# A change to a kernel

A Trainium2 kernel in raw Bass. Each change is traced through the code before it is run; then its result is given, and at the end why.

## The reference

~~~python
import numpy as np
import jax
import jax.numpy as jnp
def _softmax(x, axis=-1):
    return jax.nn.softmax(x, axis=axis)
def _gelu(x):
    return jax.nn.gelu(x, approximate=True)
def _silu(x):
    return jax.nn.silu(x)
def _sigmoid(x):
    return jax.nn.sigmoid(x)
def _layernorm(x, axis=-1, eps=1e-05):
    m = jnp.mean(x, axis=axis, keepdims=True)
    v = jnp.var(x, axis=axis, keepdims=True)
    return (x - m) / jnp.sqrt(v + eps)
def _scatter_add(tgt, idx, src, axis=0):
    return tgt.at[idx].add(src)
def _segment_sum(src, seg, n):
    return jax.ops.segment_sum(src, seg, n)
kernel_name = 'mk_cond_seq_d1_seqx_r2_1c7d14'
def setup_inputs(seed: int=0):
    np.random.seed(seed)
    _w = jnp.asarray
    def _rec_inputs():
        import jax
        import jax.numpy as jnp
        _rk = jax.random.key(seed)
        x = -0.0003929 + 0.9999 * jax.random.normal(jax.random.fold_in(_rk, 1), (4, 1024, 512), jnp.float32)
        _lenS = 1024 - jax.random.randint(jax.random.fold_in(_rk, 7), (4,), 0, max(1, 1024 // 4) + 1, jnp.int32)
        _lenS2 = 1024 - jax.random.randint(jax.random.fold_in(_rk, 8), (4,), 0, max(1, 1024 // 4) + 1, jnp.int32)
        cond_1024 = 0.00782532 + 1.00527 * jax.random.normal(jax.random.fold_in(_rk, 11), (4, 512), jnp.float32)
        return (x, cond_1024)
    x, cond_1024 = _rec_inputs()
    def _L0_cond_setup():
        import jax, jax.numpy as jnp
        import numpy as np
        B, L, D, P = (8, 1024, 512, 128)
        def _ln(x):
            m = x.mean(-1, keepdims=True)
            v = x.var(-1, keepdims=True)
            return (x - m) * jax.lax.rsqrt(v + 1e-05)
        def _s5(u, Lam_re, Lam_im, B_re, B_im, C_re, C_im, D_diag, log_step):
            Lam = Lam_re + 1j * Lam_im
            dt = jnp.exp(log_step)
            Lam_bar = jnp.exp(Lam * dt)
            Bc = B_re + 1j * B_im
            B_bar = ((Lam_bar - 1.0) / Lam)[:, None] * Bc
            Bu = jnp.einsum('bld,pd->blp', u.astype(B_bar.dtype), B_bar)
            A = jnp.broadcast_to(Lam_bar, Bu.shape)
            def binop(e1, e2):
                a1, b1 = e1
                a2, b2 = e2
                return (a1 * a2, a2 * b1 + b2)
            _, xs = jax.lax.associative_scan(binop, (A, Bu), axis=1)
            Cc = C_re + 1j * C_im
            return 2.0 * jnp.einsum('blp,dp->bld', xs, Cc).real + D_diag * u
        key = jax.random.key(seed)
        ks = jax.random.split(key, 16)
        inp = {'y': jax.random.normal(ks[0], (B, L, D), jnp.float32), 't': jax.random.normal(ks[1], (B, D), jnp.float32), 'Wm': jax.random.normal(ks[2], (D, 6 * D), jnp.float32) * 0.02, 'bm': jax.random.normal(ks[3], (6 * D,), jnp.float32) * 0.02, 'Lam_re': -0.5 * jnp.ones((P,), jnp.float32), 'Lam_im': jnp.pi * jnp.arange(P, dtype=jnp.float32), 'B_re': jax.random.normal(ks[4], (P, D), jnp.float32) / np.sqrt(D), 'B_im': jax.random.normal(ks[5], (P, D), jnp.float32) / np.sqrt(D), 'C_re': jax.random.normal(ks[6], (D, P), jnp.float32) / np.sqrt(P), 'C_im': jax.random.normal(ks[7], (D, P), jnp.float32) / np.sqrt(P), 'D_diag': jax.random.normal(ks[8], (D,), jnp.float32), 'log_step': jax.random.uniform(ks[9], (P,), jnp.float32, np.log(0.001), np.log(0.1)), 'Wc': jax.random.normal(ks[10], (D, 2 * D), jnp.float32) * 0.02, 'bc': jax.random.normal(ks[11], (2 * D,), jnp.float32) * 0.02, 'W1': jax.random.normal(ks[12], (D, 4 * D), jnp.float32) / np.sqrt(D), 'b1': jnp.zeros((4 * D,), jnp.float32), 'W2': jax.random.normal(ks[13], (4 * D, D), jnp.float32) / np.sqrt(4 * D) * 0.1, 'b2': jnp.zeros((D,), jnp.float32)}
        return inp
    _L0_cond_all = _L0_cond_setup()
    _L0_cond_in = {k: v for k, v in _L0_cond_all.items() if k in ('Wm', 'bm', 'Lam_re', 'Lam_im', 'B_re', 'B_im', 'C_re', 'C_im', 'D_diag', 'log_step', 'Wc', 'bc', 'W1', 'b1', 'W2', 'b2')}
    del _L0_cond_all
    return {'x': x, 'cond_1024': cond_1024, 'L0_cond_Wm': _L0_cond_in['Wm'], 'L0_cond_bm': _L0_cond_in['bm'], 'L0_cond_Lam_re': _L0_cond_in['Lam_re'], 'L0_cond_Lam_im': _L0_cond_in['Lam_im'], 'L0_cond_B_re': _L0_cond_in['B_re'], 'L0_cond_B_im': _L0_cond_in['B_im'], 'L0_cond_C_re': _L0_cond_in['C_re'], 'L0_cond_C_im': _L0_cond_in['C_im'], 'L0_cond_D_diag': _L0_cond_in['D_diag'], 'L0_cond_log_step': _L0_cond_in['log_step'], 'L0_cond_Wc': _L0_cond_in['Wc'], 'L0_cond_bc': _L0_cond_in['bc'], 'L0_cond_W1': _L0_cond_in['W1'], 'L0_cond_b1': _L0_cond_in['b1'], 'L0_cond_W2': _L0_cond_in['W2'], 'L0_cond_b2': _L0_cond_in['b2']}
def reference(x, cond_1024, L0_cond_Wm, L0_cond_bm, L0_cond_Lam_re, L0_cond_Lam_im, L0_cond_B_re, L0_cond_B_im, L0_cond_C_re, L0_cond_C_im, L0_cond_D_diag, L0_cond_log_step, L0_cond_Wc, L0_cond_bc, L0_cond_W1, L0_cond_b1, L0_cond_W2, L0_cond_b2):
    import jax
    import jax.numpy as jnp
    def _L0_cond_ref(y, t, Wm, bm, Lam_re, Lam_im, B_re, B_im, C_re, C_im, D_diag, log_step, Wc, bc, W1, b1, W2, b2):
        import jax, jax.numpy as jnp
        import numpy as np
        B, L, D, P = (8, 1024, 512, 128)
        def _ln(x):
            m = x.mean(-1, keepdims=True)
            v = x.var(-1, keepdims=True)
            return (x - m) * jax.lax.rsqrt(v + 1e-05)
        def _s5(u, Lam_re, Lam_im, B_re, B_im, C_re, C_im, D_diag, log_step):
            Lam = Lam_re + 1j * Lam_im
            dt = jnp.exp(log_step)
            Lam_bar = jnp.exp(Lam * dt)
            Bc = B_re + 1j * B_im
            B_bar = ((Lam_bar - 1.0) / Lam)[:, None] * Bc
            Bu = jnp.einsum('bld,pd->blp', u.astype(B_bar.dtype), B_bar)
            A = jnp.broadcast_to(Lam_bar, Bu.shape)
            def binop(e1, e2):
                a1, b1 = e1
                a2, b2 = e2
                return (a1 * a2, a2 * b1 + b2)
            _, xs = jax.lax.associative_scan(binop, (A, Bu), axis=1)
            Cc = C_re + 1j * C_im
            return 2.0 * jnp.einsum('blp,dp->bld', xs, Cc).real + D_diag * u
        mod = t @ Wm + bm
        shift_a, scale_a, gate_a, shift_ff, scale_ff, gate_ff = jnp.split(mod, 6, axis=-1)
        y_mod = _ln(y) * (1 + scale_a[:, None]) + shift_a[:, None]
        a_y = _s5(y_mod, Lam_re, Lam_im, B_re, B_im, C_re, C_im, D_diag, log_step)
        y = y + gate_a[:, None] * a_y
        cond = t @ Wc + bc
        scale_c, shift_c = jnp.split(cond, 2, axis=-1)
        y_norm = _ln(y) * (1 + scale_c[:, None]) + shift_c[:, None]
        y_mod = y_norm * (1 + scale_ff[:, None]) + shift_ff[:, None]
        h = jax.nn.gelu(y_mod @ W1 + b1)
        ff_y = h @ W2 + b2
        return y + gate_ff[:, None] * ff_y
    x = _L0_cond_ref(x, cond_1024, L0_cond_Wm, L0_cond_bm, L0_cond_Lam_re, L0_cond_Lam_im, L0_cond_B_re, L0_cond_B_im, L0_cond_C_re, L0_cond_C_im, L0_cond_D_diag, L0_cond_log_step, L0_cond_Wc, L0_cond_bc, L0_cond_W1, L0_cond_b1, L0_cond_W2, L0_cond_b2)
    return x
_drawn_inputs = setup_inputs
def setup_inputs(seed=0):
    import zlib
    import numpy as np
    out = dict(_drawn_inputs(seed))
    spreads = {'L0_cond_Lam_re': (-0.5, 0.6), 'L0_cond_b1': (0.0, 2.0), 'L0_cond_b2': (0.0, 0.1)}
    factors = {'L0_cond_Wc': 3.112, 'L0_cond_bc': 64.0}
    for name, (base, spread) in spreads.items():
        noise = np.random.default_rng([zlib.crc32(name.encode()), seed]).standard_normal(out[name].shape)
        drawn = base * np.exp(spread * noise) if base else spread * noise
        out[name] = jnp.asarray(drawn.astype(out[name].dtype))
    for name, factor in factors.items():
        out[name] = (out[name] * factor).astype(out[name].dtype)
    return out
~~~

## The kernel

This version passes the check below. Parts that the changes do not touch are left out, as marked.

~~~python
from contextlib import ExitStack
import numpy as np
import concourse.bass as bass
from concourse import mybir
F32 = mybir.dt.float32
F32R = mybir.dt.float32r
I32 = mybir.dt.int32
ALU = mybir.AluOpType
ACT = mybir.ActivationFunctionType
P = 128
BATCH, LEN, D = 4, 1024, 512
STATES = 128
TOK = 512
PER_SEQ = LEN // TOK
BLOCKS = BATCH * PER_SEQ
KD = D // P
HID = 4 * D
FT = HID // P
GROUP = 4
GROUPS = FT // GROUP
LAG = 2
EPS = 1e-5
MODS = 8
FIRST_MODS = 3
A1, S1, GA, GD, A2, S2, GB, G2 = (KD * i for i in range(8))
PARAMS = 8 * KD
SM_BIAS, SM_B1, SM_B2, SM_D, SM_RE, SM_IM, SM_STEP = 0, MODS * KD, MODS * KD + FT, MODS * KD + FT + KD, \
    MODS * KD + FT + 2 * KD, MODS * KD + FT + 2 * KD + 1, MODS * KD + FT + 2 * KD + 2
SMALLS = SM_STEP + 1
COARSE, FINE = TOK // 32, 32
ANGLES = COARSE + FINE
ROUND = 1.5 * 2.0 ** 23
# ... lines 33 to 37 left out
        part = float(np.ldexp(np.round(np.ldexp(m, b)), int(e) - b))
# ... lines 39 to 41 left out
LN2_PARTS = f32_parts(np.log(2.0), [12])
TWO_PI_PARTS = f32_parts(2 * np.pi, [10, 10])
EXP_TERMS = [1.0 / float(np.prod(np.arange(1, k + 1))) for k in range(9)]
SIN_TERMS = [(-1.0) ** k / float(np.prod(np.arange(1, 2 * k + 2))) for k in range(7)]
COS_TERMS = [(-1.0) ** k / float(np.prod(np.arange(1, 2 * k + 1))) for k in range(8)]
RSQRT_GUESS = 0x5F3759DF
def build(nc, x_in, cond_in, small_in, mod_in, b_in, c_in, w1_in, w2_in, out):
    with ExitStack() as ctx:
        def sb(name, shape, dt=F32):
            return ctx.enter_context(nc.sbuf_tensor(name, shape, dt))
        def raw(name, shape):
            with nc.sbuf_tensor(name, shape, F32) as t:
                return t
        def sem(name):
            return ctx.enter_context(nc.semaphore(name))
        w1_raw = raw("w1_raw", [P, GROUPS, KD, TOK])
        w1_lo = sb("w1_lo", [P, GROUPS, KD, TOK], F32R)
        w1_hi = sb("w1_hi", [P, GROUPS, KD, TOK], F32R)
        mod_w = raw("mod_w", [P, MODS, KD, D])
# ... lines 61 to 63 left out
        b_raw = raw("b_raw", [P, KD, 2, STATES])
        b_lo = sb("b_lo", [P, KD, 2, STATES], F32R)
        b_hi = sb("b_hi", [P, KD, 2, STATES], F32R)
        c_raw = raw("c_raw", [P, 2, D])
        c_lo = sb("c_lo", [P, 2, D], F32R)
        c_hi = sb("c_hi", [P, 2, D], F32R)
        y = sb("y", [P, 2, KD, TOK])
        t = sb("t", [P, KD, TOK])
        u2_hi = sb("u2_hi", [P, KD, TOK], F32R)
        u2_lo = sb("u2_lo", [P, KD, TOK], F32R)
        s_hi = sb("s_hi", [P, 2, TOK], F32R)
        s_lo = sb("s_lo", [P, 2, TOK], F32R)
        h_hi = sb("h_hi", [P, 2, TOK], F32R)
        h_lo = sb("h_lo", [P, 2, TOK], F32R)
        q = sb("q", [P, 2, TOK])
        r = sb("r", [P, TOK])
        small = sb("small", [P, SMALLS])
        cond = sb("cond", [P, KD, BATCH])
# ... lines 82 to 86 left out
        out_c, out_s = sb("out_c", [P, TOK]), sb("out_s", [P, TOK])
        in_c, in_s = sb("in_c", [P, TOK]), sb("in_s", [P, TOK])
        state = sb("state", [P, 2])
        col = sb("col", [P, 24])
        coli = sb("coli", [P, 1], I32)
        ramp_i = sb("ramp_i", [P, ANGLES], I32)
        ang = sb("ang", [P, 6, ANGLES])
        acc = [ctx.enter_context(nc.psum_tensor(f"acc{m}", [P, TOK], F32)) for m in range(KD)]
        hid = [ctx.enter_context(nc.psum_tensor(f"hid{m}", [P, TOK], F32)) for m in range(2)]
        aux = [ctx.enter_context(nc.psum_tensor(f"aux{m}", [P, TOK], F32)) for m in range(2)]
        mod_ps = acc[0]
        small_in_sem, cond_in_sem = sem("small_loaded"), sem("cond_loaded")
        mod_loaded = [sem(f"mod_loaded{c}") for c in range(MODS)]
        b_loaded, c_loaded = sem("b_loaded"), sem("c_loaded")
        w1_loaded = [sem(f"w1_loaded{g}") for g in range(GROUPS)]
        w2_loaded = [sem(f"w2_loaded{g}") for g in range(GROUPS)]
        x_loaded = [[sem(f"x_loaded{s}_{k}") for k in range(KD)] for s in range(2)]
        y_stored = [sem(f"y_stored{k}") for k in range(KD)]
        mean_w_set = sem("mean_w_set")
        mods_done = sem("mods_done")
        b_hi_done, c_hi_done, w1_hi_done, w2_hi_done = (sem(f"{n}_hi_done") for n in ("b", "c", "w1", "w2"))
        b_split, c_split, w1_split, w2_split = (sem(f"{n}_split") for n in ("b", "c", "w1", "w2"))
        table_step = sem("table_step")
        tables_pool = sem("tables_pool")
        table_dve = sem("table_dve")
        params_step = sem("params_step")
        half_sum = sem("half_sum")
# ... lines 114 to 139 left out
        NEWTON_FIRST, NEWTON = 1 + 3, 1 + 3 * 3
        ROT = 14
# ... lines 142 to 146 left out
            block(BLOCKS - 1, 1)
        is_last = lambda n: isinstance(n, int) and n == BLOCKS - 1
        is_first = lambda n: isinstance(n, int) and n == 0
        block = ctx.enter_context(nc.Block())
        @block.sync
        def _(sp):
            sp.dma_start(small[:], small_in).then_inc(small_in_sem, 16)
            sp.dma_start(cond[:], cond_in).then_inc(cond_in_sem, 16)
            def load_x(n, s):
                for k in range(KD):
                    if not (isinstance(n, int) and n < 2):
                        sp.wait_ge(y_stored[k], n * 16 - 16)
                    sp.dma_start(y[:, s, k, :], x_in[n, :, k, :]).then_inc(x_loaded[s][k], 16)
            def load_mod(c):
                sp.dma_start(mod_w[:, c], mod_in[c]).then_inc(mod_loaded[c], 16)
            load_x(0, 0)
            for c in range(FIRST_MODS):
                load_mod(c)
            sp.dma_start(b_raw[:], b_in).then_inc(b_loaded, 16)
            sp.dma_start(c_raw[:], c_in).then_inc(c_loaded, 16)
            for g in range(GROUPS):
                sp.dma_start(w1_raw[:, g], w1_in[g]).then_inc(w1_loaded[g], 16)
            for c in range(FIRST_MODS, MODS):
                load_mod(c)
            load_x(1, 1)
            for g in range(GROUPS):
                sp.wait_ge(mods_done, g + 1)
                sp.dma_start(w2_raw[:, g * GROUP:(g + 1) * GROUP], w2_in[:, g * GROUP:(g + 1) * GROUP])\
                    .then_inc(w2_loaded[g], 16)
            def io(n, s):
                for k in range(KD):
                    sp.wait_ge(y_out, n * KD + k + 1)
                    sp.dma_start(out[n, :, k, :], y[:, s, k, :]).then_inc(y_stored[k], 16)
            io(0, 0)
            load_x(2, 0)
# ... lines 182 to 192 left out
        def _(pool):
            nc.gpsimd.memset(mean_w[:], 1.0 / D).then_inc(mean_w_set, 1)
            steps = [0]
            def then(ins):
                steps[0] += 1
                ins.then_inc(table_step, 1)
                pool.wait_ge(table_step, steps[0])
            def ts(o, a, s1, s2, op0=ALU.mult, op1=ALU.add):
                then(nc.gpsimd.tensor_scalar(o, a, s1, s2, op0, op1))
            def tt(o, a, b, op):
                then(nc.gpsimd.tensor_tensor(o, a, b, op))
# ... lines 204 to 207 left out
            j = ang[:, 0]
            then(nc.gpsimd.tensor_copy(j, ramp_i[:]))
            pool.wait_ge(small_in_sem, 16)
            def exp(o, a, k, f, p):
                ts(p, a, -87.0, 88.0, ALU.max, ALU.min)
                ts(k, p, float(np.float32(1 / np.log(2.0))), ROUND)
                ts(k, k, ROUND, None, ALU.subtract, ALU.bypass)
                for part in LN2_PARTS:
                    ts(f, k, -part, None, ALU.mult, ALU.bypass)
                    tt(p, p, f, ALU.add)
                ts(f, p, EXP_TERMS[8], EXP_TERMS[7])
                for term in EXP_TERMS[6::-1]:
                    ts(f, f, p, term)
                ts(k, k, 127.0, 2.0 ** 23, ALU.add, ALU.mult)
                then(nc.gpsimd.tensor_copy(coli[:], k))
                tt(o, f, coli[:].bitcast(F32), ALU.mult)
            dt_c, r_c, th = c(0), c(1), c(2)
            exp(dt_c, step, c(3), c(4), c(5))
            tt(c(6), re, dt_c, ALU.mult)
            exp(r_c, c(6), c(3), c(4), c(5))
            tt(th, im, dt_c, ALU.mult)
            ts(c(3), th, float(np.float32(1 / (2 * np.pi))), ROUND)
            ts(c(3), c(3), ROUND, None, ALU.subtract, ALU.bypass)
# ... lines 231 to 244 left out
            ts(half, turns, float(np.float32(np.pi)), None, ALU.mult, ALU.bypass)
            w, sn, cs = ang[:, 2], ang[:, 3], ang[:, 4]
            tt(w, half, half, ALU.mult)
            for o, terms in ((sn, SIN_TERMS), (cs, COS_TERMS)):
                ts(o, w, terms[-1], terms[-2])
                for term in terms[-3::-1]:
                    tt(o, o, w, ALU.mult)
                    ts(o, o, term, None, ALU.add, ALU.bypass)
            tt(sn, sn, half, ALU.mult)
            tt(cs, cs, sn, ALU.mult)
            tt(sn, sn, sn, ALU.mult)
            ts(ang[:, 1], cs, 2.0, None, ALU.mult, ALU.bypass)
            ts(ang[:, 2], sn, -2.0, 1.0)
            tt(c(7), re, re, ALU.mult)
            tt(c(8), im, im, ALU.mult)
            tt(c(7), c(7), c(8), ALU.add)
            nc.gpsimd.memset(c(9), 0.0).then_inc(tables_pool, 1)
            for g in range(GROUPS):
                part = slice(g * GROUP, (g + 1) * GROUP)
                pool.wait_ge(w2_hi_done, g + 1)
                nc.gpsimd.tensor_tensor(w2_lo[:, part], w2_raw[:, part], w2_hi[:, part].bitcast(F32),
                                        ALU.subtract).then_inc(w2_split, 1)
        @block.tensor
        def _(pe):
            def product(dst, w_hi, w_lo, v_hi, v_lo, first, last):
                nc.tensor.matmul(dst, w_hi, v_hi, start=first, stop=False)
                nc.tensor.matmul(dst, w_hi, v_lo, start=False, stop=False)
                return nc.tensor.matmul(dst, w_lo, v_hi, start=False, stop=last)
            def modulation(c):
                pe.wait_ge(mod_loaded[c], 16)
                for kk in range(KD):
                    o = mod_ps[:, (c * KD + kk) * BATCH:(c * KD + kk + 1) * BATCH]
                    for k in range(KD):
                        last = nc.tensor.matmul(o, mod_w[:, c, k, kk * P:(kk + 1) * P], cond[:, k, :],
                                                start=(k == 0), stop=(k == KD - 1))
                last.then_inc(mods_done, 1)
            def mean(m, ln):
                pe.wait_ge(chunk_sum, m * 2 + ln + 1)
                nc.tensor.matmul(aux[0][:], mean_w[:], r[:], start=True, stop=True).then_inc(mean_ready, 1)
            def variance(m, ln):
                pe.wait_ge(square_sum, m * 2 + ln + 1)
                nc.tensor.matmul(aux[1][:], mean_w[:], r[:], start=True, stop=True).then_inc(var_ready, 1)
            def b_product(m, k):
                pe.wait_ge(u1_lo_done, m * KD + k + 1)
# ... lines 289 to 317 left out
            def w2_product(n, f, half):
# ... lines 319 to 322 left out
                for m in range(half * KD // 2, (half + 1) * KD // 2):
# ... lines 324 to 328 left out
                    if f == FT - 1:
                        last.then_inc(acc_done, 1)
                if half == 1 and f < FT - 1:
                    last.then_inc(w2_done, 1)
            pe.wait_ge(mean_w_set, 1)
            mean(0, 0)
            pe.wait_ge(cond_in_sem, 16)
            for c in range(FIRST_MODS):
                modulation(c)
            variance(0, 0)
            pe.wait_ge(b_split, 1)
            for k in range(KD):
                b_product(0, k)
            for c in range(FIRST_MODS, MODS):
                modulation(c)
            pe.wait_ge(c_split, 1)
            for mm in range(KD):
                c_product(0, mm)
            mean(0, 1)
            variance(0, 1)
            def front(m, f, quarter):
                at = (f, quarter)
                if at == (2, 3):
                    mean(m, 0)
# ... lines 353 to 388 left out
        def _(act):
            def copy(o, a):
                return nc.scalar.activation(o, a, ACT.Copy)
            def squares(m, ln):
                for k, o in enumerate((q[:, 0, :], q[:, 1, :], r[:], aux[1][:])):
                    act.wait_ge(centered, m * 2 * KD + ln * KD + k + 1)
                    nc.scalar.activation(o, t[:, k, :], ACT.Square).then_inc(squared, 1)
# ... lines 396 to 399 left out
            def s5_input(m, chunks):
                for k in chunks:
                    modulate(m, 0, k, A1, S1)
                    act.wait_ge(modulated, m * 2 * KD + k + 1)
                    if k >= 2:
                        act.wait_ge(b_done, m * KD + k - 1)
                    copy(s_hi[:, k % 2, :], t[:, k, :]).then_inc(u1_hi_done, 1)
# ... lines 407 to 409 left out
            def bias_y(m, s):
                for k in range(KD):
                    act.wait_ge(centered, m * 2 * KD + KD + k + 1)
                    nc.scalar.activation(y[:, s, k, :], y[:, s, k, :], ACT.Identity,
                                         bias=front_par[:, GB + k:GB + k + 1]).then_inc(y_biased, 1)
            def ff_input(m):
                for k in range(KD):
                    modulate(m, 1, k, A2, S2)
# ... lines 418 to 427 left out
            def hidden_hi(n, f):
                act.wait_ge(gelu_done, n * FT + f + 1)
                if f >= 2:
                    act.wait_ge(w2_done, n * (FT - 1) + f - 1)
                elif not is_first(n):
                    if f == 0:
                        act.wait_ge(w2_done, n * (FT - 1))
                    else:
                        act.wait_ge(acc_done, n * KD)
                copy(h_hi[:, f % 2, :], hid[f % 2][:]).then_inc(h_hi_done, 1)
            act.wait_ge(b_loaded, 16)
            copy(b_hi[:], b_raw[:]).then_inc(b_hi_done, 1)
            squares(0, 0)
            act.wait_ge(c_loaded, 16)
            copy(c_hi[:], c_raw[:]).then_inc(c_hi_done, 1)
            act.wait_ge(params_step, 3)
            s5_input(0, range(KD))
            for g in range(GROUPS):
                act.wait_ge(w1_loaded[g], 16)
                copy(w1_hi[:, g], w1_raw[:, g]).then_inc(w1_hi_done, 1)
            for c in range(2):
                states_hi(0, c)
            squares(0, 1)
            bias_y(0, 0)
            ff_input(0)
            ff_input_hi(0)
            act.wait_ge(mods_done, MODS)
            for g in range(GROUPS):
                part = slice(g * GROUP, (g + 1) * GROUP)
                act.wait_ge(w2_loaded[g], 16)
                copy(w2_hi[:, part], w2_raw[:, part]).then_inc(w2_hi_done, 1)
            def feed_forward(n, s):
                m = n + 1
# ... lines 461 to 484 left out
        def _(dve):
            def tt(o, a, b, op):
                return nc.vector.tensor_tensor(o, a, b, op)
            def add(o, a, b):
                return tt(o, a, b, ALU.add)
            def sub(o, a, b):
                return tt(o, a, b, ALU.subtract)
            def mul(o, a, b):
                return tt(o, a, b, ALU.mult)
            def low(o, whole, hi):
                return sub(o, whole, hi.bitcast(F32))
            def feature_sum(m, s, ln):
                for h in range(2):
                    if ln == 0:
                        for k in (2 * h, 2 * h + 1):
                            dve.wait_ge(x_loaded[s][k], (m - s) * 8 + 16)
                    else:
                        dve.wait_ge(y_mid, m * KD + 2 * h + 2)
                    add(q[:, h, :], y[:, s, 2 * h, :], y[:, s, 2 * h + 1, :]).then_inc(half_sum, 1)
                dve.wait_ge(half_sum, m * 4 + ln * 2 + 2)
                add(r[:], q[:, 0, :], q[:, 1, :]).then_inc(chunk_sum, 1)
            def center(m, s, ln):
                dve.wait_ge(mean_ready, m * 2 + ln + 1)
                for k in range(KD):
                    sub(t[:, k, :], y[:, s, k, :], aux[0][:]).then_inc(centered, 1)
                dve.wait_ge(squared, m * 2 * KD + ln * KD + 2)
                add(q[:, 0, :], q[:, 0, :], q[:, 1, :]).then_inc(square_pair, 1)
                dve.wait_ge(squared, m * 2 * KD + ln * KD + KD)
                add(r[:], r[:], aux[1][:]).then_inc(square_pair, 1)
                dve.wait_ge(square_pair, m * 4 + ln * 2 + 2)
                nc.vector.scalar_tensor_tensor(r[:], r[:], EPS * KD, q[:, 0, :], ALU.add, ALU.add)\
                    .then_inc(square_sum, 1)
# ... lines 517 to 519 left out
                def then(ins):
                    at[0] = at[0] + 1
                    ins.then_inc(newton, 1)
                    dve.wait_ge(newton, at[0])
# ... lines 524 to 531 left out
            def normalize(m, ln):
                for k in range(KD):
                    mul(t[:, k, :], t[:, k, :], r[:]).then_inc(normed, 1)
# ... lines 535 to 594 left out
            def output(n, s):
                for k in range(KD):
                    dve.wait_ge(acc_done, n * KD + k + 1)
                    dve.wait_ge(y_biased, n * KD + k + 1)
                    nc.vector.scalar_tensor_tensor(y[:, s, k, :], acc[k][:], gate_now[:, k:k + 1], y[:, s, k, :],
                                                   ALU.mult, ALU.add).then_inc(y_out, 1)
            def modulation(c, o, extra=0.0):
                ps = mod_ps[:, c * KD * BATCH:(c + 1) * KD * BATCH].rearrange("p (k b) -> p k b", b=BATCH)
                bias = small[:, SM_BIAS + c * KD:SM_BIAS + (c + 1) * KD].unsqueeze(2).to_broadcast([P, KD, BATCH])
                return nc.vector.scalar_tensor_tensor(o, ps, extra, bias, ALU.add, ALU.add)
            def wide(i):
                return small[:, i:i + KD].unsqueeze(2).to_broadcast([P, KD, BATCH])
            def par(i):
                return params[:, :, i:i + KD].rearrange("p b k -> p k b")
            feature_sum(0, 0, 0)
            center(0, 0, 0)
            dve.wait_ge(b_hi_done, 1)
            low(b_lo[:], b_raw[:], b_hi[:]).then_inc(b_split, 1)
            rsqrt(0, 0, 0)
            rsqrt(0, 0, 1)
            normalize(0, 0)
            dve.wait_ge(c_hi_done, 1)
            low(c_lo[:], c_raw[:], c_hi[:]).then_inc(c_split, 1)
            dve.wait_ge(mods_done, FIRST_MODS)
            modulation(0, par(S1))
            modulation(1, par(A1), 1.0)
            modulation(2, par(GA)).then_inc(params_step, 1)
            dve.wait_ge(params_step, 1)
            mul(par(GD), par(GA), wide(SM_D)).then_inc(params_step, 1)
            dve.wait_ge(params_step, 2)
            nc.vector.tensor_copy(front_par[:, 0:A2], params[:, 0, 0:A2]).then_inc(params_step, 1)
            dve.wait_ge(params_step, 3)
            s5_input_lo(0, 0, range(KD))
            dve.wait_ge(tables_pool, 1)
            def grid(i, coarse):
                if coarse:
                    return ang[:, i, 0:COARSE].unsqueeze(2).to_broadcast([P, COARSE, FINE])
                return ang[:, i, COARSE:ANGLES].unsqueeze(1).to_broadcast([P, COARSE, FINE])
            def as_grid(o):
                return o.rearrange("p (a b) -> p a b", b=FINE)
            steps = [0]
            def then(ins):
                steps[0] += 1
                ins.then_inc(table_dve, 1)
                dve.wait_ge(table_dve, steps[0])
            def c(i):
                return col[:, i:i + 1]
            mul(as_grid(out_c[:]), grid(2, True), grid(2, False)).then_inc(table_dve, 1)
            mul(as_grid(in_c[:]), grid(1, True), grid(1, False)).then_inc(table_dve, 1)
            mul(as_grid(out_s[:]), grid(1, True), grid(2, False)).then_inc(table_dve, 1)
            mul(as_grid(in_s[:]), grid(2, True), grid(1, False)).then_inc(table_dve, 1)
            steps[0] = 4
            dve.wait_ge(table_dve, 4)
            then(sub(out_c[:], out_c[:], in_c[:]))
            then(add(out_s[:], out_s[:], in_s[:]))
            re, im = small[:, SM_RE:SM_RE + 1], small[:, SM_IM:SM_IM + 1]
            then(nc.vector.reciprocal(c(10), c(7)))
            then(nc.vector.tensor_scalar(c(11), out_c[:, 0:1], c(1), 1.0, ALU.mult, ALU.subtract))
            then(mul(c(12), out_s[:, 0:1], c(1)))
            then(mul(c(13), c(12), im))
            then(nc.vector.scalar_tensor_tensor(c(13), c(11), re, c(13), ALU.mult, ALU.add))
            then(mul(c(14), c(11), im))
            then(nc.vector.scalar_tensor_tensor(c(14), c(12), re, c(14), ALU.mult, ALU.subtract))
            then(nc.vector.tensor_scalar(c(15), c(13), c(10), 2.0, ALU.mult, ALU.mult))
            then(nc.vector.tensor_scalar(c(16), c(14), c(10), 2.0, ALU.mult, ALU.mult))
            then(nc.vector.tensor_scalar(in_c[:], out_s[:], c(16), None, ALU.mult))
            then(nc.vector.scalar_tensor_tensor(in_c[:], out_c[:], c(15), in_c[:], ALU.mult, ALU.add))
            then(nc.vector.tensor_scalar(in_s[:], out_s[:], c(15), None, ALU.mult))
            then(nc.vector.scalar_tensor_tensor(in_s[:], out_c[:], c(16), in_s[:], ALU.mult, ALU.subtract))
            rotate_in(0)
            recur(0, True)
            rotate_out(0)
            for k in range(KD):
                residual(0, 0, k)
            feature_sum(0, 0, 1)
            for g in range(GROUPS):
                dve.wait_ge(w1_hi_done, g + 1)
                low(w1_lo[:, g], w1_raw[:, g], w1_hi[:, g]).then_inc(w1_split, 1)
            dve.wait_ge(mods_done, MODS)
            f1, s0, sh = (scratch[:, i] for i in range(3))
            modulation(4, f1, 1.0)
            modulation(6, par(A2), 1.0)
            modulation(7, s0)
            modulation(3, sh)
            modulation(5, par(G2)).then_inc(params_step, 1)
            dve.wait_ge(params_step, 4)
            mul(par(A2), par(A2), f1)
            mul(s0, s0, f1)
            mul(par(GB), par(G2), wide(SM_B2)).then_inc(params_step, 1)
            dve.wait_ge(params_step, 5)
            add(par(S2), s0, sh).then_inc(params_step, 1)
            dve.wait_ge(params_step, 6)
            nc.vector.tensor_copy(front_par[:, A2:PARAMS], params[:, 0, A2:PARAMS])
            nc.vector.tensor_copy(gate_now[:], params[:, 0, G2:G2 + KD]).then_inc(params_step, 1)
            center(0, 0, 1)
            rsqrt(0, 1, 0)
            rsqrt(0, 1, 1)
            normalize(0, 1)
            ff_input_lo(0)
            def feed_forward(n, s):
# ... lines 695 to 748 left out
def kernel(x, cond_1024, L0_cond_Wm, L0_cond_bm, L0_cond_Lam_re, L0_cond_Lam_im, L0_cond_B_re, L0_cond_B_im,
# ... lines 750 to 753 left out
    def rows(a, last):
        return np.asarray(a).reshape(-1, P, last).transpose(1, 0, 2)
    def cols(a):
        return np.asarray(a).reshape(-1, P).T
# ... lines 758 to 760 left out
    arrays = {
        "h_x": x_blocks.reshape(BLOCKS, P, KD, TOK),
        "h_cond": rows(np.asarray(cond_1024).T, BATCH),
        "h_small": np.concatenate([cols(L0_cond_bm), cols(L0_cond_bc), cols(L0_cond_b1), cols(L0_cond_b2),
                                    cols(L0_cond_D_diag), cols(L0_cond_Lam_re), cols(L0_cond_Lam_im),
                                    cols(L0_cond_log_step)], axis=1),
        "h_mod": np.concatenate([wm, wc], axis=0),
        "h_b": np.stack([rows(np.asarray(L0_cond_B_re).T, P), rows(np.asarray(L0_cond_B_im).T, P)], axis=2),
        "h_c": np.stack([np.asarray(L0_cond_C_re).T, np.asarray(L0_cond_C_im).T], axis=1),
# ... lines 770 to 774 left out
    args = [nc.dram_tensor(k, a.shape, F32, kind="ExternalInput").ap() for k, a in arrays.items()]
    out = nc.dram_tensor("out_y", (BLOCKS, P, KD, TOK), F32, kind="ExternalOutput").ap()
# ... lines 777 to 781 left out
~~~

## The check

Each version is built for the chip and then run in the instruction-level simulator with its race detector on. The run must end, and the outputs must be finite and agree with the reference within bounds. A version can fail by a data race, a semaphore race, a deadlock, NaN or inf, wrong values, a read of memory that it has not written, or a refusal by the build. The simulator fills memory that was never written with NaN and refuses most reads of bytes that still belong to an earlier tile.

## Change 1, to the kernel above

~~~diff
--- before.py
+++ after.py
@@ -21,12 +21,14 @@
 LAG = 2
 EPS = 1e-5
 MODS = 8
+MOD_ORDER = (1, 0, 2, 3, 4, 5, 6, 7)
 FIRST_MODS = 3
 A1, S1, GA, GD, A2, S2, GB, G2 = (KD * i for i in range(8))
 PARAMS = 8 * KD
 SM_BIAS, SM_B1, SM_B2, SM_D, SM_RE, SM_IM, SM_STEP = 0, MODS * KD, MODS * KD + FT, MODS * KD + FT + KD, \
     MODS * KD + FT + 2 * KD, MODS * KD + FT + 2 * KD + 1, MODS * KD + FT + 2 * KD + 2
-SMALLS = SM_STEP + 1
+SM_UNIT = SM_STEP + 1
+SMALLS = SM_UNIT + BATCH
 COARSE, FINE = TOK // 32, 32
 ANGLES = COARSE + FINE
 ROUND = 1.5 * 2.0 ** 23
@@ -69,10 +71,12 @@
         c_hi = sb("c_hi", [P, 2, D], F32R)
         y = sb("y", [P, 2, KD, TOK])
         t = sb("t", [P, KD, TOK])
+        mod_rows = raw("mod_rows", [P, MODS, D])
         u2_hi = sb("u2_hi", [P, KD, TOK], F32R)
         u2_lo = sb("u2_lo", [P, KD, TOK], F32R)
         s_hi = sb("s_hi", [P, 2, TOK], F32R)
         s_lo = sb("s_lo", [P, 2, TOK], F32R)
+        table_tmp = raw("table_tmp", [P, TOK])
         h_hi = sb("h_hi", [P, 2, TOK], F32R)
         h_lo = sb("h_lo", [P, 2, TOK], F32R)
         q = sb("q", [P, 2, TOK])
@@ -94,7 +98,7 @@
         acc = [ctx.enter_context(nc.psum_tensor(f"acc{m}", [P, TOK], F32)) for m in range(KD)]
         hid = [ctx.enter_context(nc.psum_tensor(f"hid{m}", [P, TOK], F32)) for m in range(2)]
         aux = [ctx.enter_context(nc.psum_tensor(f"aux{m}", [P, TOK], F32)) for m in range(2)]
-        mod_ps = acc[0]
+        mod_ps = hid[1]
         small_in_sem, cond_in_sem = sem("small_loaded"), sem("cond_loaded")
         mod_loaded = [sem(f"mod_loaded{c}") for c in range(MODS)]
         b_loaded, c_loaded = sem("b_loaded"), sem("c_loaded")
@@ -103,11 +107,15 @@
         x_loaded = [[sem(f"x_loaded{s}_{k}") for k in range(KD)] for s in range(2)]
         y_stored = [sem(f"y_stored{k}") for k in range(KD)]
         mean_w_set = sem("mean_w_set")
+        mod_product = sem("mod_product")
+        mod_copied = sem("mod_copied")
         mods_done = sem("mods_done")
         b_hi_done, c_hi_done, w1_hi_done, w2_hi_done = (sem(f"{n}_hi_done") for n in ("b", "c", "w1", "w2"))
         b_split, c_split, w1_split, w2_split = (sem(f"{n}_split") for n in ("b", "c", "w1", "w2"))
         table_step = sem("table_step")
-        tables_pool = sem("tables_pool")
+        dt_ready = sem("dt_ready")
+        radius_ready = sem("radius_ready")
+        tables_ready = sem("tables_ready")
         table_dve = sem("table_dve")
         params_step = sem("params_step")
         half_sum = sem("half_sum")
@@ -147,6 +155,21 @@
             block(BLOCKS - 1, 1)
         is_last = lambda n: isinstance(n, int) and n == BLOCKS - 1
         is_first = lambda n: isinstance(n, int) and n == 0
+        def exponential(engine, then, o, a, k, f, p):
+            def ts(o, a, s1, s2, op0=ALU.mult, op1=ALU.add):
+                then(engine.tensor_scalar(o, a, s1, s2, op0, op1))
+            ts(p, a, -87.0, 88.0, ALU.max, ALU.min)
+            ts(k, p, float(np.float32(1 / np.log(2.0))), ROUND)
+            ts(k, k, ROUND, None, ALU.subtract, ALU.bypass)
+            for part in LN2_PARTS:
+                ts(f, k, -part, None, ALU.mult, ALU.bypass)
+                then(engine.tensor_tensor(p, p, f, ALU.add))
+            ts(f, p, EXP_TERMS[8], EXP_TERMS[7])
+            for term in EXP_TERMS[6::-1]:
+                ts(f, f, p, term)
+            ts(k, k, 127.0, 2.0 ** 23, ALU.add, ALU.mult)
+            then(engine.tensor_copy(coli[:], k))
+            then(engine.tensor_tensor(o, f, coli[:].bitcast(F32), ALU.mult))
         block = ctx.enter_context(nc.Block())
         @block.sync
         def _(sp):
@@ -159,18 +182,25 @@
                     sp.dma_start(y[:, s, k, :], x_in[n, :, k, :]).then_inc(x_loaded[s][k], 16)
             def load_mod(c):
                 sp.dma_start(mod_w[:, c], mod_in[c]).then_inc(mod_loaded[c], 16)
+            def load_w1(g):
+                sp.dma_start(w1_raw[:, g], w1_in[g]).then_inc(w1_loaded[g], 16)
             load_x(0, 0)
-            for c in range(FIRST_MODS):
+            for c in MOD_ORDER[:2]:
                 load_mod(c)
             sp.dma_start(b_raw[:], b_in).then_inc(b_loaded, 16)
+            for c in MOD_ORDER[2:4]:
+                load_mod(c)
             sp.dma_start(c_raw[:], c_in).then_inc(c_loaded, 16)
+            load_mod(MOD_ORDER[4])
+            load_w1(0)
+            for c in MOD_ORDER[5:]:
+                load_mod(c)
+            load_w1(1)
+            load_x(1, 1)
+            for g in range(2, GROUPS):
+                load_w1(g)
             for g in range(GROUPS):
-                sp.dma_start(w1_raw[:, g], w1_in[g]).then_inc(w1_loaded[g], 16)
-            for c in range(FIRST_MODS, MODS):
-                load_mod(c)
-            load_x(1, 1)
-            for g in range(GROUPS):
-                sp.wait_ge(mods_done, g + 1)
+                sp.wait_ge(mod_product, MOD_ORDER.index(g) + 1)
                 sp.dma_start(w2_raw[:, g * GROUP:(g + 1) * GROUP], w2_in[:, g * GROUP:(g + 1) * GROUP])\
                     .then_inc(w2_loaded[g], 16)
             def io(n, s):
@@ -208,23 +238,9 @@
             j = ang[:, 0]
             then(nc.gpsimd.tensor_copy(j, ramp_i[:]))
             pool.wait_ge(small_in_sem, 16)
-            def exp(o, a, k, f, p):
-                ts(p, a, -87.0, 88.0, ALU.max, ALU.min)
-                ts(k, p, float(np.float32(1 / np.log(2.0))), ROUND)
-                ts(k, k, ROUND, None, ALU.subtract, ALU.bypass)
-                for part in LN2_PARTS:
-                    ts(f, k, -part, None, ALU.mult, ALU.bypass)
-                    tt(p, p, f, ALU.add)
-                ts(f, p, EXP_TERMS[8], EXP_TERMS[7])
-                for term in EXP_TERMS[6::-1]:
-                    ts(f, f, p, term)
-                ts(k, k, 127.0, 2.0 ** 23, ALU.add, ALU.mult)
-                then(nc.gpsimd.tensor_copy(coli[:], k))
-                tt(o, f, coli[:].bitcast(F32), ALU.mult)
             dt_c, r_c, th = c(0), c(1), c(2)
-            exp(dt_c, step, c(3), c(4), c(5))
-            tt(c(6), re, dt_c, ALU.mult)
-            exp(r_c, c(6), c(3), c(4), c(5))
+            exponential(nc.gpsimd, then, dt_c, step, c(3), c(4), c(5))
+            nc.gpsimd.memset(c(9), 0.0).then_inc(dt_ready, 1)
             tt(th, im, dt_c, ALU.mult)
             ts(c(3), th, float(np.float32(1 / (2 * np.pi))), ROUND)
             ts(c(3), c(3), ROUND, None, ALU.subtract, ALU.bypass)
@@ -245,20 +261,62 @@
             ts(half, turns, float(np.float32(np.pi)), None, ALU.mult, ALU.bypass)
             w, sn, cs = ang[:, 2], ang[:, 3], ang[:, 4]
             tt(w, half, half, ALU.mult)
-            for o, terms in ((sn, SIN_TERMS), (cs, COS_TERMS)):
-                ts(o, w, terms[-1], terms[-2])
-                for term in terms[-3::-1]:
-                    tt(o, o, w, ALU.mult)
-                    ts(o, o, term, None, ALU.add, ALU.bypass)
+            def step_of(ins):
+                steps[0] += 1
+                ins.then_inc(table_step, 1)
+                pool.wait_ge(table_step, steps[0] - 1)
+            step_of(nc.gpsimd.tensor_scalar(cs, w, COS_TERMS[-1], COS_TERMS[-2], ALU.mult, ALU.add))
+            step_of(nc.gpsimd.tensor_scalar(sn, w, SIN_TERMS[-1], SIN_TERMS[-2], ALU.mult, ALU.add))
+            for sin_term, cos_term in zip(SIN_TERMS[-3::-1], COS_TERMS[-3:0:-1]):
+                step_of(nc.gpsimd.tensor_tensor(cs, cs, w, ALU.mult))
+                step_of(nc.gpsimd.tensor_tensor(sn, sn, w, ALU.mult))
+                step_of(nc.gpsimd.tensor_scalar(cs, cs, cos_term, None, ALU.add, ALU.bypass))
+                step_of(nc.gpsimd.tensor_scalar(sn, sn, sin_term, None, ALU.add, ALU.bypass))
+            tt(cs, cs, w, ALU.mult)
+            ts(cs, cs, COS_TERMS[0], None, ALU.add, ALU.bypass)
             tt(sn, sn, half, ALU.mult)
             tt(cs, cs, sn, ALU.mult)
             tt(sn, sn, sn, ALU.mult)
             ts(ang[:, 1], cs, 2.0, None, ALU.mult, ALU.bypass)
             ts(ang[:, 2], sn, -2.0, 1.0)
-            tt(c(7), re, re, ALU.mult)
-            tt(c(8), im, im, ALU.mult)
-            tt(c(7), c(7), c(8), ALU.add)
-            nc.gpsimd.memset(c(9), 0.0).then_inc(tables_pool, 1)
+            def grid(i, coarse):
+                if coarse:
+                    return ang[:, i, 0:COARSE].unsqueeze(2).to_broadcast([P, COARSE, FINE])
+                return ang[:, i, COARSE:ANGLES].unsqueeze(1).to_broadcast([P, COARSE, FINE])
+            def as_grid(o):
+                return o.rearrange("p (a b) -> p a b", b=FINE)
+            def side(o, a, b, op):
+                steps[0] += 1
+                nc.gpsimd.tensor_tensor(o, a, b, op).then_inc(table_step, 1)
+            side(as_grid(out_c[:]), grid(2, True), grid(2, False), ALU.mult)
+            side(as_grid(in_c[:]), grid(1, True), grid(1, False), ALU.mult)
+            side(as_grid(out_s[:]), grid(1, True), grid(2, False), ALU.mult)
+            tt(as_grid(in_s[:]), grid(2, True), grid(1, False), ALU.mult)
+            side(out_c[:], out_c[:], in_c[:], ALU.subtract)
+            tt(out_s[:], out_s[:], in_s[:], ALU.add)
+            pool.wait_ge(radius_ready, 1)
+            ts(c(11), out_c[:, 0:1], r_c, 1.0, ALU.mult, ALU.subtract)
+            tt(c(12), out_s[:, 0:1], r_c, ALU.mult)
+            side(c(13), c(11), re, ALU.mult)
+            side(c(14), c(12), im, ALU.mult)
+            side(c(15), c(12), re, ALU.mult)
+            tt(c(16), c(11), im, ALU.mult)
+            side(c(13), c(13), c(14), ALU.add)
+            tt(c(15), c(15), c(16), ALU.subtract)
+            ts(c(17), c(13), c(10), 2.0, ALU.mult, ALU.mult)
+            ts(c(18), c(15), c(10), 2.0, ALU.mult, ALU.mult)
+            ts(in_c[:], out_c[:], c(17), None, ALU.mult, ALU.bypass)
+            ts(in_s[:], out_s[:], c(18), None, ALU.mult, ALU.bypass)
+            tt(in_c[:], in_c[:], in_s[:], ALU.add)
+            ts(in_s[:], out_s[:], c(17), None, ALU.mult, ALU.bypass)
+            ts(table_tmp[:], out_c[:], c(18), None, ALU.mult, ALU.bypass)
+            nc.gpsimd.tensor_tensor(in_s[:], table_tmp[:], in_s[:], ALU.subtract).then_inc(tables_ready, 1)
+            pool.wait_ge(c_hi_done, 1)
+            nc.gpsimd.tensor_tensor(c_lo[:], c_raw[:], c_hi[:].bitcast(F32), ALU.subtract).then_inc(c_split, 1)
+            for g in range(GROUPS):
+                pool.wait_ge(w1_hi_done, g + 1)
+                nc.gpsimd.tensor_tensor(w1_lo[:, g], w1_raw[:, g], w1_hi[:, g].bitcast(F32),
+                                        ALU.subtract).then_inc(w1_split, 1)
             for g in range(GROUPS):
                 part = slice(g * GROUP, (g + 1) * GROUP)
                 pool.wait_ge(w2_hi_done, g + 1)
@@ -270,13 +328,22 @@
                 nc.tensor.matmul(dst, w_hi, v_hi, start=first, stop=False)
                 nc.tensor.matmul(dst, w_hi, v_lo, start=False, stop=False)
                 return nc.tensor.matmul(dst, w_lo, v_hi, start=False, stop=last)
-            def modulation(c):
+            def modulation(i):
+                c = MOD_ORDER[i]
+                if i >= KD:
+                    pe.wait_ge(mod_copied, i - KD + 1)
                 pe.wait_ge(mod_loaded[c], 16)
+                for k in range(KD):
+                    last = nc.tensor.matmul(acc[i % KD][0:BATCH, :], cond[:, k, :], mod_w[:, c, k, :],
+                                            start=(k == 0), stop=(k == KD - 1))
+                last.then_inc(mod_product, 1)
+            def turn(i):
+                c = MOD_ORDER[i]
+                pe.wait_ge(mod_copied, i + 1)
                 for kk in range(KD):
-                    o = mod_ps[:, (c * KD + kk) * BATCH:(c * KD + kk + 1) * BATCH]
-                    for k in range(KD):
-                        last = nc.tensor.matmul(o, mod_w[:, c, k, kk * P:(kk + 1) * P], cond[:, k, :],
-                                                start=(k == 0), stop=(k == KD - 1))
+                    last = nc.tensor.matmul(mod_ps[:, (c * KD + kk) * BATCH:(c * KD + kk + 1) * BATCH],
+                                            mod_rows[0:BATCH, c, kk * P:(kk + 1) * P],
+                                            small[0:BATCH, SM_UNIT:SM_UNIT + BATCH], start=True, stop=True)
                 last.then_inc(mods_done, 1)
             def mean(m, ln):
                 pe.wait_ge(chunk_sum, m * 2 + ln + 1)
@@ -333,19 +400,31 @@
             pe.wait_ge(mean_w_set, 1)
             mean(0, 0)
             pe.wait_ge(cond_in_sem, 16)
-            for c in range(FIRST_MODS):
-                modulation(c)
+            modulation(0)
             variance(0, 0)
+            modulation(1)
+            pe.wait_ge(small_in_sem, 16)
+            turn(0)
+            modulation(2)
+            turn(1)
+            modulation(3)
+            turn(2)
             pe.wait_ge(b_split, 1)
             for k in range(KD):
                 b_product(0, k)
-            for c in range(FIRST_MODS, MODS):
-                modulation(c)
+            turn(3)
+            modulation(4)
+            modulation(5)
+            turn(4)
             pe.wait_ge(c_split, 1)
             for mm in range(KD):
                 c_product(0, mm)
+            modulation(6)
             mean(0, 1)
+            modulation(7)
             variance(0, 1)
+            for i in (5, 6, 7):
+                turn(i)
             def front(m, f, quarter):
                 at = (f, quarter)
                 if at == (2, 3):
@@ -435,23 +514,39 @@
                     else:
                         act.wait_ge(acc_done, n * KD)
                 copy(h_hi[:, f % 2, :], hid[f % 2][:]).then_inc(h_hi_done, 1)
+            def mod_row(i):
+                act.wait_ge(mod_product, i + 1)
+                copy(mod_rows[0:BATCH, MOD_ORDER[i], :], acc[i % KD][0:BATCH, :]).then_inc(mod_copied, 1)
+            def w1_part(g):
+                act.wait_ge(w1_loaded[g], 16)
+                copy(w1_hi[:, g], w1_raw[:, g]).then_inc(w1_hi_done, 1)
+            squares(0, 0)
             act.wait_ge(b_loaded, 16)
             copy(b_hi[:], b_raw[:]).then_inc(b_hi_done, 1)
-            squares(0, 0)
+            mod_row(0)
+            mod_row(1)
+            mod_row(2)
+            act.wait_ge(params_step, 3)
+            s5_input(0, range(KD))
             act.wait_ge(c_loaded, 16)
             copy(c_hi[:], c_raw[:]).then_inc(c_hi_done, 1)
-            act.wait_ge(params_step, 3)
-            s5_input(0, range(KD))
-            for g in range(GROUPS):
-                act.wait_ge(w1_loaded[g], 16)
-                copy(w1_hi[:, g], w1_raw[:, g]).then_inc(w1_hi_done, 1)
+            mod_row(3)
+            w1_part(0)
+            mod_row(4)
+            mod_row(5)
+            w1_part(1)
             for c in range(2):
                 states_hi(0, c)
+            w1_part(2)
+            mod_row(6)
             squares(0, 1)
-            bias_y(0, 0)
+            mod_row(7)
+            w1_part(3)
+            act.wait_ge(params_step, 7)
             ff_input(0)
             ff_input_hi(0)
-            act.wait_ge(mods_done, MODS)
+            bias_y(0, 0)
+            act.wait_ge(mod_product, MODS)
             for g in range(GROUPS):
                 part = slice(g * GROUP, (g + 1) * GROUP)
                 act.wait_ge(w2_loaded[g], 16)
@@ -606,15 +701,27 @@
                 return small[:, i:i + KD].unsqueeze(2).to_broadcast([P, KD, BATCH])
             def par(i):
                 return params[:, :, i:i + KD].rearrange("p b k -> p k b")
+            steps = [0]
+            def then(ins):
+                steps[0] += 1
+                ins.then_inc(table_dve, 1)
+                dve.wait_ge(table_dve, steps[0])
+            def c(i):
+                return col[:, i:i + 1]
+            re, im = small[:, SM_RE:SM_RE + 1], small[:, SM_IM:SM_IM + 1]
+            dve.wait_ge(small_in_sem, 16)
+            then(mul(c(7), re, re))
+            then(mul(c(8), im, im))
+            then(add(c(7), c(7), c(8)))
+            then(nc.vector.reciprocal(c(10), c(7)))
             feature_sum(0, 0, 0)
             center(0, 0, 0)
-            dve.wait_ge(b_hi_done, 1)
-            low(b_lo[:], b_raw[:], b_hi[:]).then_inc(b_split, 1)
+            dve.wait_ge(dt_ready, 1)
+            then(mul(c(6), re, c(0)))
+            exponential(nc.vector, then, c(1), c(6), c(19), c(20), c(21))
+            nc.vector.memset(c(22), 0.0).then_inc(radius_ready, 1)
             rsqrt(0, 0, 0)
             rsqrt(0, 0, 1)
-            normalize(0, 0)
-            dve.wait_ge(c_hi_done, 1)
-            low(c_lo[:], c_raw[:], c_hi[:]).then_inc(c_split, 1)
             dve.wait_ge(mods_done, FIRST_MODS)
             modulation(0, par(S1))
             modulation(1, par(A1), 1.0)
@@ -624,52 +731,20 @@
             dve.wait_ge(params_step, 2)
             nc.vector.tensor_copy(front_par[:, 0:A2], params[:, 0, 0:A2]).then_inc(params_step, 1)
             dve.wait_ge(params_step, 3)
+            normalize(0, 0)
+            dve.wait_ge(b_hi_done, 1)
+            low(b_lo[:], b_raw[:], b_hi[:]).then_inc(b_split, 1)
             s5_input_lo(0, 0, range(KD))
-            dve.wait_ge(tables_pool, 1)
-            def grid(i, coarse):
-                if coarse:
-                    return ang[:, i, 0:COARSE].unsqueeze(2).to_broadcast([P, COARSE, FINE])
-                return ang[:, i, COARSE:ANGLES].unsqueeze(1).to_broadcast([P, COARSE, FINE])
-            def as_grid(o):
-                return o.rearrange("p (a b) -> p a b", b=FINE)
-            steps = [0]
-            def then(ins):
-                steps[0] += 1
-                ins.then_inc(table_dve, 1)
-                dve.wait_ge(table_dve, steps[0])
-            def c(i):
-                return col[:, i:i + 1]
-            mul(as_grid(out_c[:]), grid(2, True), grid(2, False)).then_inc(table_dve, 1)
-            mul(as_grid(in_c[:]), grid(1, True), grid(1, False)).then_inc(table_dve, 1)
-            mul(as_grid(out_s[:]), grid(1, True), grid(2, False)).then_inc(table_dve, 1)
-            mul(as_grid(in_s[:]), grid(2, True), grid(1, False)).then_inc(table_dve, 1)
-            steps[0] = 4
-            dve.wait_ge(table_dve, 4)
-            then(sub(out_c[:], out_c[:], in_c[:]))
-            then(add(out_s[:], out_s[:], in_s[:]))
-            re, im = small[:, SM_RE:SM_RE + 1], small[:, SM_IM:SM_IM + 1]
-            then(nc.vector.reciprocal(c(10), c(7)))
-            then(nc.vector.tensor_scalar(c(11), out_c[:, 0:1], c(1), 1.0, ALU.mult, ALU.subtract))
-            then(mul(c(12), out_s[:, 0:1], c(1)))
-            then(mul(c(13), c(12), im))
-            then(nc.vector.scalar_tensor_tensor(c(13), c(11), re, c(13), ALU.mult, ALU.add))
-            then(mul(c(14), c(11), im))
-            then(nc.vector.scalar_tensor_tensor(c(14), c(12), re, c(14), ALU.mult, ALU.subtract))
-            then(nc.vector.tensor_scalar(c(15), c(13), c(10), 2.0, ALU.mult, ALU.mult))
-            then(nc.vector.tensor_scalar(c(16), c(14), c(10), 2.0, ALU.mult, ALU.mult))
-            then(nc.vector.tensor_scalar(in_c[:], out_s[:], c(16), None, ALU.mult))
-            then(nc.vector.scalar_tensor_tensor(in_c[:], out_c[:], c(15), in_c[:], ALU.mult, ALU.add))
-            then(nc.vector.tensor_scalar(in_s[:], out_s[:], c(15), None, ALU.mult))
-            then(nc.vector.scalar_tensor_tensor(in_s[:], out_c[:], c(16), in_s[:], ALU.mult, ALU.subtract))
+            dve.wait_ge(tables_ready, 1)
             rotate_in(0)
             recur(0, True)
             rotate_out(0)
             for k in range(KD):
                 residual(0, 0, k)
             feature_sum(0, 0, 1)
-            for g in range(GROUPS):
-                dve.wait_ge(w1_hi_done, g + 1)
-                low(w1_lo[:, g], w1_raw[:, g], w1_hi[:, g]).then_inc(w1_split, 1)
+            center(0, 0, 1)
+            rsqrt(0, 1, 0)
+            rsqrt(0, 1, 1)
             dve.wait_ge(mods_done, MODS)
             f1, s0, sh = (scratch[:, i] for i in range(3))
             modulation(4, f1, 1.0)
@@ -686,9 +761,6 @@
             dve.wait_ge(params_step, 6)
             nc.vector.tensor_copy(front_par[:, A2:PARAMS], params[:, 0, A2:PARAMS])
             nc.vector.tensor_copy(gate_now[:], params[:, 0, G2:G2 + KD]).then_inc(params_step, 1)
-            center(0, 0, 1)
-            rsqrt(0, 1, 0)
-            rsqrt(0, 1, 1)
             normalize(0, 1)
             ff_input_lo(0)
             def feed_forward(n, s):
@@ -763,7 +835,7 @@
         "h_cond": rows(np.asarray(cond_1024).T, BATCH),
         "h_small": np.concatenate([cols(L0_cond_bm), cols(L0_cond_bc), cols(L0_cond_b1), cols(L0_cond_b2),
                                     cols(L0_cond_D_diag), cols(L0_cond_Lam_re), cols(L0_cond_Lam_im),
-                                    cols(L0_cond_log_step)], axis=1),
+                                    cols(L0_cond_log_step), np.eye(P, BATCH, dtype=np.float32)], axis=1),
         "h_mod": np.concatenate([wm, wc], axis=0),
         "h_b": np.stack([rows(np.asarray(L0_cond_B_re).T, P), rows(np.asarray(L0_cond_B_im).T, P)], axis=2),
         "h_c": np.stack([np.asarray(L0_cond_C_re).T, np.asarray(L0_cond_C_im).T], axis=1),
~~~

### Trace

1. Hunks in order.
- Constants: `MOD_ORDER`, `SM_UNIT`, and `SMALLS` grows by 4 columns.
- SBUF: `mod_rows` [P,8,512] is raw after `t`, and `table_tmp` [P,512] is raw after `s_lo`. `mod_ps` moves from `acc[0]` to `hid[1]`.
- Semaphores: `mod_product`, `mod_copied`, `dt_ready`, `radius_ready`, `tables_ready` are new; `tables_pool` goes.
- `exponential` is now shared by two engines.
- SP: loads reordered, and the w2 loads wait on `mod_product`.
- Pool: exp, interleaved sin/cos, the grid tables, `c_lo` and `w1_lo`.
- PE: `modulation` writes rows into `acc[i % KD]`, and `turn` transposes into `hid[1]`.
- ACT: `mod_row`, `w1_part`, new order, wait `params_step` 7.
- DVE: radius arithmetic first, tables removed, params before `normalize`. Host: `np.eye(P, BATCH)` appended.

2. Space. `raw` closes its context at once, so the next `sb` takes its bytes. `mod_rows` is 8*512*4 = 16384 B, exactly `u2_hi` plus `u2_lo` (8192 each). `table_tmp` is 2048 B, the first half of `h_hi`. Only `small` grows the permanent total, by 16 B. The named large buffers come to 214 KiB including the four tables, and the small ones to roughly 3 KiB; the version before the change, only 16 B smaller, passed, so space is not at issue.

3. Does `small` hold the identity? Columns: 24+8 biases, 16, 4, 4, 3, then 4. SM_STEP = 32+16+4+4+2 = 58, so SM_UNIT = 59 and SMALLS = 63, which the host array matches. PE executes `pe.wait_ge(small_in_sem, 16)` before `turn(0)`.

4. Row product shapes. lhsT `cond[:, k, :]` is [128,4] and rhs `mod_w[:, c, k, :]` is [128,512]; the output [4,512] fills one 2 KiB bank. In `turn`, lhsT is [4,128] and rhs [4,4] identity, output [128,4] at `(c*KD+kk)*BATCH`, the layout DVE's `modulation` reads. Each turn matmul has `start=True`; the Trainium skill's PSUM page says this clears bits, not data, so earlier columns survive.

5. Is `acc` reused too early? i=4 writes `acc[0]` after `mod_copied` 1, i=5 after 2, i=7 writes `acc[3]` after 4. ACT copies in order i = 0..7. `turn(7)` waits `mod_copied` 8, so every acc read is over before the feed-forward.

6. Can PE write `hid[1]` while DVE reads it? DVE reads slots 0..2 after `mods_done` 3, which is turns of c = 1,0,2: the right set. PE's next write is `turn(3)`, after four `b_product` calls whose first line waits `u1_lo_done`; DVE produces that in `s5_input_lo`, after those reads. Slots 3..7 are read only after `mods_done` 8. The next user is `w1_product`, whose waits are left out; its `u2_lo` input comes from `ff_input_lo(0)`, later on DVE. The banks of `b_product` and `c_product` are left out too.

7. w2 over `mod_w`. The declarations are left out, but the old waits show group g over chunk g. New thresholds: g=0 → 2, g=1 → 1, g=2 → 3, g=3 → 4, each the product that consumed `mod_w[:, g]`. ACT waits `mod_product` 8 before any `w2_hi`.

8. `mod_rows` against u2. `turn` reads end at `mods_done` 8. DVE waits for that, then reaches `params_step` 7: 3 early, then `modulation(5)`=4, GB=5, S2=6, gate=7. ACT's `act.wait_ge(params_step, 7)` precedes `ff_input_hi(0)`, and DVE's `ff_input_lo(0)` follows its own wait. The overlay is ordered.

9. That wait also replaces an ordering. Previously ACT's read of `front_par[A2:]` was covered because center came after params on DVE. Center now comes first, but `ff_input(0)` and `bias_y(0, 0)` both stand after wait 7. The tail copy into `front_par` has no increment, yet the gate copy behind it does, on a strict FIFO engine. `bias_y` after `ff_input_hi` still waits `centered`, and `output` waits `y_biased`.

10. sin/cos interleave. `step_of` waits for the count minus one. cs is step N, sn N+1; after sn the wait is N, so cs is complete before `cs*w`; after that the wait is N+1, so sn is complete. The middle trip repeats this. Could N+1 complete before N? The GPSIMD page has each core taking instructions in order and completion needing all eight, so no. Trips: SIN_TERMS[-3::-1] has 5 terms (4..0), COS_TERMS[-3:0:-1] has 5 (5..1); the cosine's last `*w` and `+COS_TERMS[0]` follow with full waits. Both polynomials are whole.

11. Pool tables. Three `side` plus one `tt`, which waits for all four, then one `side` plus `tt`. c13 = c11*re + c12*im and c15 = c12*re − c11*im, as before; c17 and c18 are the old c15 and c16. in_c = out_c*c17 + out_s*c18; in_s = `table_tmp` (out_c*c18) − out_s*c17. The algebra matches, and `in_s` is overwritten only after the awaited add. DVE waits `tables_ready` before `rotate_in`.

12. Shared scratch. `coli` is used by Pool's exp up to `dt_ready`, and by DVE's exp after waiting for it. DVE writes c(7), c(8), c(10), c(6), c(1), c(19..22); Pool's printed ones are 0, 2..5, 9, 11..18. Pool reads c(1) and c(10) after `radius_ready`, whose memset follows self-waited steps. Whether hidden Pool lines 231 to 244 touch c(6), c(7), c(8) or `coli` is left out.

13. `table_tmp` against `h_hi`. ACT first writes `h_hi` after `squares(0, 1)`, which waits on DVE work behind `tables_ready`. Closed.

14. `c_lo` and `w1_lo` on Pool share bytes with their raw tensors; Pool waits `c_hi_done` and `w1_hi_done` g+1, so ACT has read them. All are SBUF, legal for Pool. DVE's exp uses SBUF `tensor_scalar`, `tensor_tensor`, `tensor_copy`, all legal.

15. Is there a cycle? ACT squares → DVE center → PE variance → `modulation(1)`, while ACT does `b_hi` and rows 0..2 → turns 0..2 → DVE params 3, normalize, `b_split` → `b_product` → `turn(3)` after ACT's row 3. `turn(4)` needs row 4, behind `w1_part(0)`, which needs only a DMA. Row 5 needs `modulation(5)`, placed before `turn(4)`. Row 6 needs `modulation(6)` after `c_product`, whose `states_hi` precedes row 6. `c_split` needs `c_hi`, before row 3. `squares(0, 1)` needs `mean(0, 1)`, just after `modulation(6)`. Row 7 needs `modulation(7)`, before variance; turns 5..7 then run. Pool waits on `radius_ready`, and DVE waits only on the earlier `dt_ready`. No cycle.

16. Normalisation. `normalize(0, 0)` and `normalize(0, 1)` run later, but no printed instruction between writes `r` or `t`. ACT's `s5_input` waits through `modulate`, left out and unchanged.

17. Weighing. No fault follows from the printed lines. The riskiest new access is `mod_rows` lying over `u2_hi`/`u2_lo`, closed by `act.wait_ge(params_step, 7)` behind `dve.wait_ge(mods_done, MODS)`. Remaining doubt rests on the hidden col uses and hidden bank choices. The forecast is a pass.

Verdict before the run: it passes the check (chance of passing: 84 in 100).

### Result

The version passed the check.

## Why change 1 passed

A near version gave wrong values:

~~~text
output 0 (4, 1024, 512): relative error 1.250e-01 (under 2e-2 is asked for); farthest at (3, 272, 52): 1.9503746032714844 for 0.18784330785274506
~~~

From that version to this one:

~~~diff
--- before.py
+++ after.py
@@ -311,5 +311,5 @@
             ts(in_s[:], out_s[:], c(17), None, ALU.mult, ALU.bypass)
             ts(table_tmp[:], out_c[:], c(18), None, ALU.mult, ALU.bypass)
-            nc.gpsimd.tensor_tensor(in_s[:], in_s[:], table_tmp[:], ALU.subtract).then_inc(tables_ready, 1)
+            nc.gpsimd.tensor_tensor(in_s[:], table_tmp[:], in_s[:], ALU.subtract).then_inc(tables_ready, 1)
             pool.wait_ge(c_hi_done, 1)
             nc.gpsimd.tensor_tensor(c_lo[:], c_raw[:], c_hi[:].bitcast(F32), ALU.subtract).then_inc(c_split, 1)
~~~

The subtraction order can be lost when the table code moves from DVE to Pool, because the fused instruction is split there. The removed DVE line, `scalar_tensor_tensor(in_s[:], out_c[:], c(16), in_s[:], ALU.mult, ALU.subtract)`, computes `out_c*c16 - in_s`, where `in_s` holds `out_s*c15`. On Pool these two factors are `c(18)` and `c(17)`. The product `out_c*c18` goes to `table_tmp`, and the last instruction must subtract the old `in_s` from it: `tensor_tensor(in_s[:], table_tmp[:], in_s[:], ALU.subtract)`.

The near version differs only in that line's operand order. It gives `out_s*c17 - out_c*c18`, the exact negative, so every entry of the input sine table changes sign while `in_c` keeps its own. The buffers, engine, waits and the `tables_ready` increment are the same, so neither ordering nor written memory differs. The values stay finite, and the run reports only a relative error of 1.250e-01, against the 2e-2 asked for.

The deciding rule comes from the code: the operand order of `ALU.subtract`, compared with the removed line. The message shows its effect. How `rotate_in` spreads the wrong sign is left out, and its path to the output point (3, 272, 52) is not run in isolation.

On a chip. No chip run of this version is shown, and a pass in the simulator leaves that open.

The trace in hindsight. The forecast was right. Step 11 decided it: it wrote `in_s` as `table_tmp` (out_c*c18) − out_s*c17 and matched it to the old algebra.

Step 15 is false in "DVE waits only on the earlier `dt_ready`": DVE also waits `tables_ready`, but only after its memset has raised `radius_ready`, so there is still no cycle.

Step 2's 214 KiB recounts, but includes the left-out w2 tensors at 64 KiB. Step 7's overlay, step 6's banks, step 12's hidden column uses and step 16's `modulate` rested on left-out lines. The pass settles those doubts for the simulator only.

To carry over. When a fused `scalar_tensor_tensor` with `ALU.subtract` is split into separate products and a `tensor_tensor` on another engine, write out which product is the minuend before and after, since a swapped order changes no wait and no buffer.
